# A change to a kernel

A Trainium2 kernel in raw Bass. Each change is traced through the code before it is run; then its result is given, and at the end why.

## The inputs

From the reference program:

~~~python
kernel_name = 'mk_gps_d1_gnn_r8_88e38e'
~~~

The reference program's inputs, by name, type and shape:

~~~text
x: float32 [6250, 256]
src: int32 [200000]
dst: int32 [200000]
L0_gnn_W1: float32 [256, 128]
L0_gnn_b1: float32 [128]
L0_gnn_W2: float32 [128, 1]
L0_gnn_b2: float32 [1]
L0_mix_kln_weight: float32 [8, 1, 32]
L0_mix_kln_bias: float32 [8, 1, 32]
L0_mix_vln_weight: float32 [8, 1, 32]
L0_mix_vln_bias: float32 [8, 1, 32]
L0_ffn_router_w1: float32 [256, 128]
L0_ffn_router_b1: float32 [128]
L0_ffn_router_w2: float32 [128, 6]
L0_ffn_router_b2: float32 [6]
L0_ffn_expert_w1: float32 [6, 256, 256]
L0_ffn_expert_b1: float32 [6, 256]
L0_ffn_expert_w2: float32 [6, 256, 256]
L0_ffn_expert_b2: float32 [6, 256]
L0_ffn_expert_w3: float32 [6, 256, 256]
L0_ffn_expert_b3: float32 [6, 256]
~~~

## The kernel

This version passes the check below. Parts that the changes do not touch are left out, as marked.

~~~python
from contextlib import ExitStack
import numpy as np
import concourse.bass as bass
from concourse import mybir
ALU = mybir.AluOpType
ACT = mybir.ActivationFunctionType
AX = mybir.AxisListType
F32 = mybir.dt.float32
I32 = mybir.dt.int32
U32 = mybir.dt.uint32
P = 128
NODES, DIM = 6250, 256
EDGES = 200000
HID = 128
HEADS = 8
HEAD_DIM = DIM // HEADS
EXPERTS = 6
HALVES = DIM // P
LN_EPS = 1e-5
HEAD_EPS = 1e-5
BLOCKS = -(-NODES // P)
LAST_ROWS = NODES - (BLOCKS - 1) * P
ROW = DIM + 1
LEVELS = 18
# ... lines 25 to 37 stand in the diff
DST_MASK = 2**DST_BITS - 1
BLOCK_SHIFT = DST_BITS + 7
KEY_BASE = 0x38000000
PAD_KEY = float(np.array([KEY_BASE | (BLOCKS * P) << DST_BITS], np.int32).view(np.float32)[0])
CHUNKS = -(-EDGES // P)
GROUP = 11
GROUPS_PER_BLOCK = 3
STEPS_PER_BLOCK = GROUP * GROUPS_PER_BLOCK
STEPS = STEPS_PER_BLOCK * BLOCKS
assert STEPS >= CHUNKS + BLOCKS - 1
# ... lines 48 to 64 left out
    return level not in (TURNED, LEVELS - 1, LEVELS)
# ... lines 66 to 80 left out
def gps_layer(nc, a, out, y_table):
    with ExitStack() as ctx:
        def sb(name, shape, dt=F32):
            return ctx.enter_context(nc.sbuf_tensor(name, shape, dt))
        def sem(name):
            return ctx.enter_context(nc.semaphore(name))
        base = sb("base", [P, BLOCKS, DIM])
# ... lines 88 to 105 left out
        gathered = gath_mem[:, 0:GROUP * ROW].rearrange("p (s n) -> p s n", s=GROUP)
        onehot = sort_mem[:, :].rearrange("p (s n) -> p s n", s=STEPS_PER_BLOCK)
        used = [0]
        def early(n):
            at = used[0]
            used[0] += n
            assert used[0] <= (BLOCKS + 1) * ROW
            return acc_mem[:, at:at + n]
        def slots(t, n=2):
            return t.rearrange("p (s n) -> p s n", s=n)
        xnT = feat_mem[:, :].rearrange("p (h n) -> p h n", h=HALVES)
# ... lines 117 to 127 stand in the diff
        late = [0]
        def after(n):
            at = late[0]
            late[0] += n
            assert late[0] <= HALVES * BLOCKS * P
            return feat_mem[:, at:at + n]
        w1, w2, w3 = (after(EXPERTS * HALVES * DIM).rearrange("p (e h n) -> p e h n", e=EXPERTS, h=HALVES) for _ in range(3))
        x2, xn2, y_acc = after(DIM), after(DIM), after(DIM)
        next_T, this_T = (after(DIM).rearrange("p (h n) -> p h n", h=HALVES) for _ in range(2))
        router_hid = after(P)
        gates_T = after(P)[0:EXPERTS, :]
        h1_T, h2_T = (after(2 * DIM).rearrange("p (s h n) -> p s h n", s=2, h=HALVES) for _ in range(2))
        ident, lane, centre, ones, same_head = (sb(n, [P, P]) for n in ("ident", "lane", "centre", "ones", "same_head"))
        kv = sb("kv", [P, HALVES, P])
        gnn_w1, router_w1 = sb("gnn_w1", [P, HALVES, HID]), sb("router_w1", [P, HALVES, HID])
        gnn_w2, gnn_b1, gnn_b2, router_b1 = (sb(n, [P, 1]) for n in ("gnn_w2", "gnn_b1", "gnn_b2", "router_b1"))
        router_w2, router_b2 = sb("router_w2", [P, EXPERTS]), sb("router_b2", [1, EXPERTS])
        b1, b2 = sb("b1", [P, EXPERTS, HALVES]), sb("b2", [P, EXPERTS, HALVES])
        b3 = sb("b3", [EXPERTS, DIM])
        row_no, row_odd = sb("row_no", [P, 1], I32), sb("row_odd", [P, 1], I32)
        sign = sb("sign", [P, 2])
        bound = sb("bound", [P, BLOCKS + 1], I32)
        below = sb("below", [P, 2, BLOCKS + 1])
        cut = acc_mem[:, used[0]:used[0] + (BLOCKS + 1) * (COLS // P)].rearrange("p (b c) -> p b c", b=BLOCKS + 1)
        used[0] += (BLOCKS + 1) * (COLS // P)
        assert used[0] <= (BLOCKS + 1) * ROW
        counts = sb("counts", [BLOCKS, 8])
        chunk_w, neg_block, acc_w = (sb(n, [BLOCKS, P]) for n in ("chunk_w", "neg_block", "acc_w"))
        upto = sb("upto", [BLOCKS, BLOCKS])
        edge_no = sb("edge_no", [P, STEP_TILES])
        last_block, step_limit, late_block = (sb(n, [BLOCKS, 1]) for n in ("last_block", "step_limit", "late_block"))
        late_flag = sb("late_flag", [1, 1], I32)
# ... lines 160 to 166 stand in the diff
        exp_sum, probs, top, top_i = sb("exp_sum", [P, 2]), sb("probs", [P, 8]), sb("top", [P, 8]), sb("top_i", [P, 8], U32)
        top_f, top_w = sb("top_f", [P, 2]), sb("top_w", [P, 4])
        gate_1, gate_2, gates = (sb(n, [P, EXPERTS]) for n in ("gate_1", "gate_2", "gates"))
        turned = ctx.enter_context(nc.psum_tensor("turned", [P, COLS], F32))
        front = ctx.enter_context(nc.psum_tensor("front", [P, COLS], F32))
# ... lines 172 to 174 left out
        ps_dev = slots(bank(1))
        ps_devT = bank(1).rearrange("p (h n) -> p h n", h=HALVES)
        ps_hid = bank(2)[:, 0:2 * P]
        ps_var = bank(2)[:, 2 * P + BLOCKS:2 * P + BLOCKS + 2 * HEADS]
        ps_z = bank(3)[:, 0:HALVES * (P + 1)].rearrange("p (h n) -> p h n", h=HALVES)
        ps_logit = bank(2)[:, 2 * P:2 * P + BLOCKS]
        ps_z_row = bank(0)[:, 0:DIM].rearrange("p (h n) -> p h n", h=HALVES)
        ps_mix = [front[:, s * MIX_TILES * DIM:(s + 1) * MIX_TILES * DIM].rearrange("p (t n) -> p t n", t=MIX_TILES) for s in range(2)]
        ps_counts = bank(3)[0:BLOCKS, 0:4]
        ps_end = bank(3)[0:BLOCKS, 4:5]
        ps_sum = [turned[:, BANK * i:BANK * i + ROW] for i in range(SUM_BANKS)]
        ps_late = turned[0:1, STEPS:STEPS + 1]
        ps_h1, ps_h2 = (bank(n)[:, 0:DIM].rearrange("p (h n) -> p h n", h=HALVES) for n in range(2))
        ps_y = bank(3)[:, 0:DIM]
        ps_x2T = bank(2)[:, 0:DIM].rearrange("p (h n) -> p h n", h=HALVES)
        ps_b3 = bank(2)[:, 0:DIM]
        ps_router = bank(2)[:, DIM:DIM + P]
        ps_l = bank(2)[:, DIM:DIM + EXPERTS]
# ... lines 193 to 199 stand in the diff
            acc_row_ready pick_ready pick_used picked_ps tables_ready acc_zeroed
            idx_staged slot_free onehot_ready sum_ps sum_added
            late_ready ffn_step ffn_pass x2_var x2_std x2_norm x2T_ps x2T_ready router_ps router_ready logits_ps logit_max_ready
            exp_ready top_diff_ready top_exp_ready gates_ready gatesT_ps gatesT_ready b3_ps this_ready y_begun
            h1_ps h1_ready h2_ps h2_ready ey_ps ey_added row_stored""".split()
        S = {name: sem(name) for name in names}
# ... lines 206 to 221 stand in the diff
            return t[:, half * HALF:(half + 1) * HALF]
        block = ctx.enter_context(nc.Block())
        @block.sync
        def _(sp):
            sp.dma_start(src_in[0:LOAD_ROWS, :], a["src"].rearrange("(p c) -> p c", p=LOAD_ROWS)).then_inc(S["edges_loaded"], 16)
            sp.dma_start(dst_in[0:LOAD_ROWS, :], a["dst"].rearrange("(p c) -> p c", p=LOAD_ROWS)).then_inc(S["edges_loaded"], 16)
            sp.dma_start(base[:, 0:FULL, :], a["x"][0:FULL * P, :].rearrange("(b p) d -> p b d", p=P)).then_inc(S["x_loaded"], 16)
            sp.wait_ge(S["x_zeroed"], 1)
            sp.dma_start(base[0:LAST_ROWS, FULL, :], a["x"][FULL * P:NODES, :]).then_inc(S["x_loaded"], 16)
            sp.dma_start(gnn_w1[:, :, :], a["L0_gnn_W1"].rearrange("(h p) n -> p h n", p=P)).then_inc(S["small_loaded"], 16)
            sp.dma_start(gnn_b1[:, :], a["L0_gnn_b1"].rearrange("(p o) -> p o", o=1)).then_inc(S["small_loaded"], 16)
            sp.dma_start(gnn_w2[:, :], a["L0_gnn_W2"]).then_inc(S["small_loaded"], 16)
            sp.dma_start(gnn_b2[:, :], a["L0_gnn_b2"].partition_broadcast(P)).then_inc(S["small_loaded"], 16)
            sp.dma_start(router_w1[:, :, :], a["L0_ffn_router_w1"].rearrange("(h p) n -> p h n", p=P)).then_inc(S["small_loaded"], 16)
            sp.dma_start(router_b1[:, :], a["L0_ffn_router_b1"].rearrange("(p o) -> p o", o=1)).then_inc(S["small_loaded"], 16)
            sp.dma_start(router_w2[:, :], a["L0_ffn_router_w2"]).then_inc(S["small_loaded"], 16)
            sp.dma_start(router_b2[:, :], a["L0_ffn_router_b2"].rearrange("(o e) -> o e", o=1)).then_inc(S["small_loaded"], 16)
            sp.dma_start(b3[:, :], a["L0_ffn_expert_b3"]).then_inc(S["small_loaded"], 16)
            with nc.allow_non_contiguous_dma(reason="biases and head weights with the feature on the partition, once"):
                for bias, name in ((b1, "L0_ffn_expert_b1"), (b2, "L0_ffn_expert_b2")):
                    for h in range(HALVES):
                        sp.dma_start(bias[:, :, h], a[name][:, h * P:(h + 1) * P].rearrange("e p -> p e")).then_inc(S["small_loaded"], 16)
                for t, name in ((k_col_w, "kln_weight"), (k_col_b, "kln_bias")):
                    for h in range(HALVES):
                        rows = a["L0_mix_" + name].rearrange("g o c -> (g o c)")[h * P:(h + 1) * P]
                        sp.dma_start(t[:, h:h + 1], rows.rearrange("(p o) -> p o", o=1)).then_inc(S["ln_loaded"], 16)
# ... lines 248 to 261 stand in the diff
                    sp.dma_start(w[:, e, :, :], a[name][e].rearrange("(h p) n -> p h n", p=P)).then_inc(S["weights_loaded"], 16)
            def store_all(first):
                with sp.Fori(0, FULL) as b:
                    sp.wait_ge(S["ey_added"], 1 + EXPERTS * (first + b + 1))
                    sp.dma_start(out[bass.ds(b * P, P), :], y_acc).then_inc(S["row_stored"], 16)
                sp.wait_ge(S["ey_added"], 1 + EXPERTS * (first + BLOCKS))
                sp.dma_start(out[FULL * P:NODES, :], y_acc[0:LAST_ROWS, :]).then_inc(S["row_stored"], 16)
                sp.wait_ge(S["row_stored"], 1 + 16 * (first + BLOCKS))
            store_all(0)
            with sp.If(sp.value_load(late_flag[:, :], min_val=0, max_val=1)):
                store_all(BLOCKS)
        @block.gpsimd
        def _(pool):
            nc.gpsimd.memset(base[:, FULL, :], 0.0).then_inc(S["x_zeroed"], 1)
            nc.gpsimd.iota(row_no[:, :], pattern=[[0, 1]], base=0, channel_multiplier=1).then_inc(S["consts"], 1)
            nc.gpsimd.iota(bound[:, :], pattern=[[1, BLOCKS + 1]], base=0, channel_multiplier=0).then_inc(S["consts"], 1)
# ... lines 278 to 281 left out
            nc.gpsimd.iota(step_limit[:, :], pattern=[[0, 1]], base=STEPS_PER_BLOCK + NORM_AT + 1, channel_multiplier=STEPS_PER_BLOCK,
                           allow_small_or_imprecise_dtypes=True).then_inc(S["pool_step"], 1)
            nc.gpsimd.memset(dst_ahead[:, STEPS:TABLE].bitcast(F32), 0.0).then_inc(S["consts"], 1)
            nc.gpsimd.memset(rel_ahead[:, STEPS:TABLE], 0.0).then_inc(S["consts"], 1)
            nc.gpsimd.memset(ln_eps[:, :], LN_EPS).then_inc(S["consts"], 1)
            nc.gpsimd.memset(ones[:, :], 1.0).then_inc(S["consts"], 1)
            nc.gpsimd.memset(neg_block[:, :], -float(P)).then_inc(S["consts"], 1)
            nc.gpsimd.memset(acc_w[:, :], float(ROW)).then_inc(S["consts"], 1)
# ... lines 290 to 295 stand in the diff
                           allow_small_or_imprecise_dtypes=True).then_inc(S["consts"], 1)
            nc.gpsimd.iota(edge_no[:, :], pattern=[[P, STEP_TILES]], base=0, channel_multiplier=1,
                           allow_small_or_imprecise_dtypes=True).then_inc(S["consts"], 1)
            nc.gpsimd.iota(step_no, pattern=[[1, STEPS]], base=0, channel_multiplier=0,
                           allow_small_or_imprecise_dtypes=True).then_inc(S["consts"], 1)
            pool.wait_ge(S["pool_step"], 6)
            nc.gpsimd.affine_select(out=ident[:, :], in_=ident[:, :], compare_op=ALU.not_equal, fill=1.0, base=0,
                                    pattern=[[-1, P]], channel_multiplier=1).then_inc(S["consts"], 1)
            nc.gpsimd.affine_select(out=upto[:, :], in_=upto[:, :], compare_op=ALU.is_ge, fill=0.0, base=0,
                                    pattern=[[1, BLOCKS]], channel_multiplier=-1).then_inc(S["consts"], 1)
            nc.gpsimd.affine_select(out=last_block[:, :], in_=last_block[:, :], compare_op=ALU.not_equal, fill=1.0,
                                    base=-(BLOCKS - 1), pattern=[[0, 1]], channel_multiplier=1).then_inc(S["pool_step"], 1)
            nc.gpsimd.affine_select(out=step_limit[:, :], in_=step_limit[:, :], compare_op=ALU.not_equal, fill=float(2 * STEPS),
                                    base=-(BLOCKS - 1), pattern=[[0, 1]], channel_multiplier=1).then_inc(S["pool_step"], 1)
            pool.wait_ge(S["consts"], N_CONSTS - 1)
            pool.wait_ge(S["pool_step"], 8)
            for h in range(P // HEAD_DIM):
                part = slice(h * HEAD_DIM, (h + 1) * HEAD_DIM)
                nc.gpsimd.memset(same_head[part, part], 1.0).then_inc(S["pool_step"], 1)
                nc.gpsimd.memset(head_mean[part, h:h + 1], 1.0 / (HEAD_DIM - 1)).then_inc(S["pool_step"], 1)
            n = 8 + 2 * (P // HEAD_DIM)
            pool.wait_ge(S["pool_step"], n)
            nc.gpsimd.tensor_scalar(centre[:, :], same_head[:, :], -1.0 / HEAD_DIM, None, ALU.mult).then_inc(S["pool_step"], 1)
            pool.wait_ge(S["pool_step"], n + 1)
            nc.gpsimd.tensor_tensor(centre[:, :], centre[:, :], ident[:, :], ALU.add).then_inc(S["consts"], 1)
            pool.nop().then_inc(S["zed_ready"], 1)
            pool.wait_ge(S["x_stats_ready"], BLOCKS)
            nc.gpsimd.tensor_scalar(x_bias, x_mean_var[:, :, 1], LN_EPS, None, ALU.add).then_inc(S["pool_step"], 1)
            pool.wait_ge(S["pool_step"], n + 2)
            nc.gpsimd.tensor_tensor(x_rstd, x_bias, minus_half[:, :], ALU.pow).then_inc(S["pool_step"], 1)
            pool.wait_ge(S["pool_step"], n + 3)
            nc.gpsimd.tensor_tensor(x_bias, x_mean_var[:, :, 0], x_rstd, ALU.mult).then_inc(S["pool_step"], 1)
            pool.wait_ge(S["pool_step"], n + 4)
            nc.gpsimd.tensor_scalar(x_bias, x_bias, -1.0, None, ALU.mult).then_inc(S["x_norm"], 1)
            n += 4
# ... lines 331 to 345 stand in the diff
            n += SPREAD_LINKS * (PAIRS + 1)
            pool.wait_ge(S["gate_ready"], 1)
            nc.gpsimd.tensor_tensor(y_scale, x_rstd, gate, ALU.mult).then_inc(S["y_params"], 1)
            nc.gpsimd.tensor_tensor(y_bias, x_bias, gate, ALU.mult).then_inc(S["y_params"], 1)
            pool.wait_ge(S["ln_loaded"], 16 * N_MIX_LOADS)
            pool.wait_ge(S["z_copied"], 2)
            for h in range(HALVES):
                last = nc.gpsimd.tensor_scalar(diag_sum[:, h, :], ident[:, :], z_sum[:, h:h + 1], None, ALU.mult)
                last.then_inc(S["diag_ready"], 1)
            nc.gpsimd.tensor_tensor(kw_sum, k_col_w, z_sum, ALU.mult).then_inc(S["pool_step"], 1)
            nc.gpsimd.tensor_tensor(kv_a, kv_a, v_row_w, ALU.mult).then_inc(S["pool_step"], 1)
            nc.gpsimd.tensor_scalar(kv_b, v_row_b, float(NODES), None, ALU.mult).then_inc(S["pool_step"], 1)
            pool.wait_ge(S["z_row_ready"], 1)
            nc.gpsimd.tensor_tensor(z_row, z_row, v_row_w, ALU.mult).then_inc(S["pool_step"], 1)
            pool.wait_ge(S["pool_step"], n + 4)
            nc.gpsimd.tensor_tensor(kv_b, kv_b, z_row, ALU.add).then_inc(S["pool_step"], 1)
            pool.wait_ge(S["pool_step"], n + 5)
            for h in range(HALVES):
                nc.gpsimd.tensor_scalar(kv_a[:, h, :], kv_a[:, h, :], k_col_w[:, h:h + 1], None, ALU.mult).then_inc(S["pool_step"], 1)
                nc.gpsimd.tensor_scalar(kv_b[:, h, :], kv_b[:, h, :], k_col_b[:, h:h + 1], None, ALU.mult).then_inc(S["pool_step"], 1)
                nc.gpsimd.tensor_scalar(z_row[:, h, :], v_row_b[:, h, :], kw_sum[:, h:h + 1], None, ALU.mult).then_inc(S["pool_step"], 1)
            pool.wait_ge(S["pool_step"], n + 5 + 3 * HALVES)
            nc.gpsimd.tensor_tensor(kv_a, kv_a, kv_b, ALU.add).then_inc(S["pool_step"], 1)
            pool.wait_ge(S["pool_step"], n + 6 + 3 * HALVES)
            nc.gpsimd.tensor_tensor(kv_a, kv_a, z_row, ALU.add).then_inc(S["pool_step"], 1)
            pool.wait_ge(S["pool_step"], n + 7 + 3 * HALVES)
            nc.gpsimd.tensor_tensor(kv_a, kv_a, same_head[:, :].unsqueeze(1).broadcast_to([P, HALVES, P]),
                                    ALU.mult).then_inc(S["pool_step"], 1)
            pool.wait_ge(S["pool_step"], n + 8 + 3 * HALVES)
            nc.gpsimd.tensor_scalar(kv_a, kv_a, 1.0 / NODES, None, ALU.mult).then_inc(S["pool_step"], 1)
# ... lines 376 to 398 stand in the diff
            with nc.gpsimd.Fori(0, BLOCKS) as i:
                for g in range(GROUPS_PER_BLOCK):
                    pool.wait_ge(S["idx_staged"], GROUPS_PER_BLOCK * i + g + 1)
                    for start, end in RUNS:
                        pool.wait_ge(S["sum_ps"], STEPS_PER_BLOCK * i + g * GROUP + end + STEPS_PER_BLOCK - GROUP)
                        pool.nop().then_inc(S["slot_free"], 1)
                        for slot in range(start, end):
                            j = g * GROUP + slot
                            nc.gpsimd.indirect_dma_start(
                                out=gathered[:, slot, :], out_offset=None, in_=y_table,
# ... lines 409 to 416 stand in the diff
            act.wait_ge(S["x_loaded"], 32)
            act.wait_ge(S["x_norm"], 1)
            def norm(u, tiles):
                act.wait_ge(S["xT_ps"], u)
                for s in range(tiles):
                    act.wait_ge(S["x_norm"], 1)
                    nc.scalar.activation(xs[:, s, :], base[:, 2 * u + s, :], ACT.Identity, bias=x_bias[:, bass.ds(2 * u + s, 1)],
                                         scale=x_rstd[:, bass.ds(2 * u + s, 1)]).then_inc(S["xs_ready"], 1)
            def keep_turned(u, tiles):
                act.wait_ge(S["xT_ps"], u + 1)
                act.wait_ge(S["dev_ps"], u)
                act.wait_ge(S["xT_filed"], u)
                nc.scalar.activation(xsT[:, :, 0:tiles * P], ps_xT[:, :, 0:tiles * P], ACT.Copy).then_inc(S["xT_ready"], 1)
            def file_turned(u, tiles):
                act.wait_ge(S["xT_ready"], u + 1)
                act.wait_ge(S["x_norm"], 1)
                nc.scalar.activation(xnT[:, :, bass.ds(2 * P * u, tiles * P)], xsT[:, :, 0:tiles * P], ACT.Copy).then_inc(S["xT_filed"], 1)
            def front_round(u):
                tiles, next_tiles, far_tiles = (2 if not isinstance(u, int) or u + k < PAIRS else 1 for k in range(3))
                act.wait_ge(S["devT_ps"], u + 1)
                act.wait_ge(S["var_ps"], u)
                nc.scalar.activation(sqT[:, :, 0:tiles * P], ps_devT[:, :, 0:tiles * P], ACT.Square).then_inc(S["square_ready"], 1)
                act.wait_ge(S["hid_ps"], u + 1)
                nc.scalar.activation(hid[:, 0:tiles * P], ps_hid[:, 0:tiles * P], ACT.Relu, bias=gnn_b1[:, 0:1]).then_inc(S["hid_ready"], 1)
                following = not isinstance(u, int) or u + 1 <= PAIRS
                if following:
                    keep_turned(u + 1, next_tiles)
                act.wait_ge(S["dev_ps"], u + 1)
# ... lines 445 to 451 stand in the diff
                    file_turned(u + 1, next_tiles)
            norm(0, 2)
            keep_turned(0, 2)
            norm(1, 2)
            file_turned(0, 2)
            front_round(0)
# ... lines 458 to 475 stand in the diff
                d = distance(bit)
                for half in range(2):
                    act.wait_ge(half_turned[half], turns_before(level, bit))
                    if d == HALF:
                        if half == 1:
                            nc.scalar.activation(half_view(into, 1), half_view(turned, 1), ACT.Copy).then_inc(upper_copied[1], 1)
                        else:
                            act.nop().then_inc(upper_copied[0], 1)
# ... lines 484 to 503 stand in the diff
            act.wait_ge(S["steps_ps"], 2)
            act.wait_ge(S["chunk_ready"], 1)
            nc.scalar.activation(step_acc, front[0:1, 0:STEPS], ACT.Copy).then_inc(S["acc_row_ready"], 1)
            act.wait_ge(S["picked_ps"], 1)
            nc.scalar.activation(step_rel, front[:, 0:STEPS], ACT.Copy).then_inc(S["tables_ready"], 1)
            def stage(i, g):
                at = slice(g * GROUP, (g + 1) * GROUP)
                act.wait_ge(S["sum_ps"], STEPS_PER_BLOCK * i + GROUP * (g + 1))
                act.wait_ge(S["tables_ready"], 3)
                nc.scalar.activation(step_idx[:, at], dst_ahead[:, bass.ds(STEPS_PER_BLOCK * i + GROUP * g, GROUP)],
                                     ACT.Copy).then_inc(S["idx_staged"], 1)
            def relu(m, slot, ps_done, ps, sb_t, bias, ready):
                act.wait_ge(ps_done, m + 1)
                for h in range(HALVES):
                    nc.scalar.activation(sb_t[:, slot % 2, h, :], ps[:, h, :], ACT.Relu, bias=bias[:, slot, h:h + 1]).then_inc(ready, 1)
# ... lines 519 to 567 left out
        def _(pe):
            pe.nop().then_inc(S["z_summed"], 1)
            pe.nop().then_inc(S["sum_ps"], STEPS_PER_BLOCK)
            pe.wait_ge(S["consts"], N_CONSTS)
            pe.wait_ge(S["small_loaded"], 16 * N_SMALL)
            pe.wait_ge(S["z_zeroed"], 1)
            def turn_rows(u, tiles):
                pe.wait_ge(S["xs_ready"], 2 * u + tiles)
                pe.wait_ge(S["xT_ready"], u)
                for s in range(tiles):
                    for h in range(HALVES):
                        last = nc.tensor.transpose(ps_xT[:, h, s * P:(s + 1) * P], xs[:, s, h * P:(h + 1) * P], ident[:, :])
                last.then_inc(S["xT_ps"], 1)
            def sum_z(u, tiles):
# ... lines 582 to 590 stand in the diff
                width = tiles * P
                if not isinstance(u, int) or u + 1 <= PAIRS:
                    turn_rows(u + 1, next_tiles)
                pe.wait_ge(S["xT_ready"], u + 1)
                pe.wait_ge(S["dev_ready"], u)
# ... lines 596 to 602 stand in the diff
                pe.wait_ge(S["square_ready"], u + 1)
                for s in range(tiles):
                    for h in range(HALVES):
# ... lines 606 to 613 stand in the diff
                    nc.tensor.matmul(ps_logit[:, bass.ds(2 * u + s, 1)], hid[:, s * P:(s + 1) * P], gnn_w2[:, :], start=True, stop=True)
                    for h in range(HALVES):
                        at = s * HEADS + h * heads
# ... lines 617 to 629 stand in the diff
                    nc.tensor.matmul(ps_z_row[:, h, :], ones[:, :], diag_sum[:, h, :], start=True, stop=True).then_inc(S["z_row_ps"], 1)
            def mix(batch):
                if batch == 0:
                    pe.wait_ge(S["kv_final"], 1)
                if batch >= 2:
                    pe.wait_ge(S["mix_done"], batch - 1)
                for t in range(batch * MIX_TILES, min(batch * MIX_TILES + MIX_TILES, BLOCKS)):
                    sums = ps_mix[batch % 2][:, t % MIX_TILES, :]
                    nc.tensor.matmul(sums, ident[:, :], base[:, t, :], start=True, stop=False)
                    for h in range(HALVES):
                        last = nc.tensor.matmul(sums[:, h * P:(h + 1) * P], xnT[:, h, t * P:(t + 1) * P], kv[:, h, :],
                                                start=False, stop=(h == 1))
                last.then_inc(S["mix_ps"], 1)
            def turn(level, bit):
                held = keys[exchanges_before(level, bit) % 2]
                for half in range(2):
                    pe.wait_ge(sorted_half[half], instructions_before(level, bit))
# ... lines 647 to 666 stand in the diff
            last.then_inc(S["counts_ps"], 1)
            pe.wait_ge(S["counts_ready"], 2)
            nc.tensor.matmul(ps_end, upto[:, :], counts[:, 4:5], start=True, stop=True).then_inc(S["ends_ps"], 1)
            pe.wait_ge(S["past_ready"], 2)
            pe.wait_ge(S["mix_done"], MIX_BATCHES)
            for ps, w in ((turned, chunk_w), (front, acc_w)):
                for at in range(0, STEPS, BANK):
                    to = min(at + BANK, STEPS)
                    last = nc.tensor.matmul(ps[:, at:to], w[:, :], past_block[:, at:to], start=True, stop=True)
                last.then_inc(S["steps_ps"], 1)
            pe.wait_ge(S["edges_ready"], 2)
            pe.wait_ge(S["chunk_ready"], 1)
            pe.wait_ge(S["acc_row_ready"], 1)
            picks = 0
            for tile in range(STEP_TILES):
                at, to = tile * P, min(tile * P + P, STEPS)
                sources = [c for c in (tile - 1, tile) if c >= 0]
                for c in sources:
                    chosen = pick[:, picks % PICKS, 0:to - at]
                    picks += 1
                    pe.wait_ge(S["pick_ready"], picks)
                    nc.tensor.matmul(turned[:, at:to], dst_of_edge[:, c * P:c * P + P], chosen, start=(c == sources[0]), stop=(c == tile))
# ... lines 689 to 702 left out
            def first_layer(n, e):
# ... lines 704 to 707 left out
                for o in range(HALVES):
                    for h in range(HALVES):
                        last = nc.tensor.matmul(ps_h1[:, o, :], w1[:, e, h, o * P:(o + 1) * P], this_T[:, h, :],
                                                start=(h == 0), stop=(h == 1))
                last.then_inc(S["h1_ps"], 1)
            def second_layer(m, e):
                pe.wait_ge(S["h2_ready"], HALVES * m + HALVES)
                pe.wait_ge(S["h1_ready"], HALVES * m + 2 * HALVES)
                for o in range(HALVES):
                    for h in range(HALVES):
                        last = nc.tensor.matmul(ps_h2[:, o, :], w2[:, e, h, o * P:(o + 1) * P], h1_T[:, e % 2, h, :],
                                                start=(h == 0), stop=(h == 1))
                last.then_inc(S["h2_ps"], 1)
            def third_layer(m, e):
                pe.wait_ge(S["ey_added"], m + 1)
                pe.wait_ge(S["h2_ready"], HALVES * m + 2 * HALVES)
                for h in range(HALVES):
                    last = nc.tensor.matmul(ps_y, h2_T[:, e % 2, h, :], w3[:, e, h, :], start=(h == 0), stop=(h == 1))
                last.then_inc(S["ey_ps"], 1)
            def pe_round(i, n, steps, experts, lead):
                for j in range(STEPS_PER_BLOCK):
# ... lines 729 to 742 left out
                    if lead and j == TURN_AT:
                        pe.wait_ge(S["x2_norm"], n + 2)
                        pe.wait_ge(S["y_begun"], n + 1)
                        for h in range(HALVES):
                            last = nc.tensor.transpose(ps_x2T[:, h, :], xn2[:, h * P:(h + 1) * P], ident[:, :])
                        last.then_inc(S["x2T_ps"], 1)
                    if lead and j == ROUTER_AT:
                        pe.wait_ge(S["x2T_ready"], n + 2)
                        for h in range(HALVES):
                            last = nc.tensor.matmul(ps_router, router_w1[:, h, :], next_T[:, h, :], start=(h == 0), stop=(h == 1))
# ... lines 753 to 771 left out
        def _(dve):
# ... lines 773 to 802 left out
            def exchange(level, bit, half):
# ... lines 804 to 828 left out
                for t, op in ((0, ALU.min), (1, ALU.max)):
                    if bit == level - 1:
                        last = nc.vector.scalar_tensor_tensor(o[:, :, t, :], sides[1 - r], -1.0, sides[r], ALU.mult, op)
                    else:
                        last = nc.vector.tensor_tensor(o[:, :, t, :], sides[0], sides[1], op)
# ... lines 834 to 852 left out
                nc.vector.tensor_tensor(cut, keys_at, limits, ALU.is_lt).then_inc(S["below_ready"], 1)
                dve.wait_ge(S["below_ready"], 2 * n + 1)
                nc.vector.tensor_reduce(below[:, n, :], cut, AX.X, ALU.add).then_inc(S["below_ready"], 1)
# ... lines 856 to 874 left out
            for tile in range(STEP_TILES):
                at, to = tile * P, min(tile * P + P, STEPS)
# ... lines 877 to 894 left out
            def add_sums(i, j):
                at = STEPS_PER_BLOCK * i + j
# ... lines 897 to 901 left out
            def normalise(n, b, steps, piece):
                links = FFN_LINKS * n + piece
# ... lines 904 to 929 left out
            def route(n, j):
                links = FFN_LINKS * n + N_NORM
# ... lines 932 to 1008 left out
def kernel(**inputs):
# ... lines 1010 to 1018 left out
    y_table = nc.dram_tensor("gated_rows", (BLOCKS * P, ROW), F32, kind="Internal").ap()
# ... lines 1020 to 1022 left out
~~~

## The check

Each version is built for the chip and then run in the instruction-level simulator with its race detector on. The run must end, and the outputs must be finite and agree with the reference within bounds. A version can fail by a data race, a semaphore race, a deadlock, NaN or inf, wrong values, a read of memory that it has not written, or a refusal by the build. The simulator fills memory that was never written with NaN and refuses most reads of bytes that still belong to an earlier tile.

## Change 1, to the kernel above

~~~diff
--- before.py
+++ after.py
@@ -25,13 +25,15 @@
 COLS = 2**LEVELS // P
 HALF = COLS // 2
 TURNED = 7
-FRONT_FIRST = (1, 11)
-FRONT_AT = {8: (11, 14), 9: (14, 17), 10: (17, 20), 11: (20, 22)}
-FRONT_END = 12
-MIX_LEVELS = (15, 16, 17)
+FRONT_FIRST = (1, 7)
+FRONT_AT = {(8, 6): (7, 9), (9, 6): (9, 11), (10, 6): (11, 13), (11, 10): (13, 14), (11, 6): (14, 16), (12, 11): (16, 17),
+            (12, 6): (17, 19), (13, 12): (19, 20), (13, 6): (20, 22)}
+FRONT_END = ((14, 13), (14, 6), (15, 14))
+GATED_AT = {(15, 6): (0, 16), (16, 15): (16, 32), (16, 6): (32, 49)}
+MIX_AT = {(16, 6): (0, 2), (17, 16): (2, 5), (17, 6): (5, 8), (18, 17): (8, 11), (18, 6): (11, 13)}
 MIX_TILES = 4
 MIX_BATCHES = -(-BLOCKS // MIX_TILES)
-Y_TILES = 4
+Y_SLOTS = 4
 LOAD_ROWS = 125
 LOAD_COLS = EDGES // LOAD_ROWS
 DST_BITS = 13
@@ -117,11 +119,12 @@
         x_stats = early(6 * BLOCKS).rearrange("p (b n) -> p b n", n=6)
         x_mean_var = early(2 * BLOCKS).rearrange("p (b n) -> p b n", n=2)
         x_rstd, x_bias, gate, y_scale, y_bias = (early(BLOCKS) for _ in range(5))
-        xs, dev, zed = (slots(early(2 * DIM)) for _ in range(3))
+        xs, dev = (slots(early(2 * DIM)) for _ in range(2))
+        zed = early(2 * HALVES * (P + 1)).rearrange("p (k n) -> p k n", n=P + 1)
         xsT, sqT = (early(2 * DIM).rearrange("p (h n) -> p h n", h=HALVES) for _ in range(2))
         hid = early(2 * P)
-        y_out = early(2 * Y_TILES * ROW).rearrange("p (s t n) -> p s t n", s=2, t=Y_TILES)
-        std, std_eps, over_std = (early(2 * HEADS) for _ in range(3))
+        y_out = slots(early(Y_SLOTS * ROW), Y_SLOTS)
+        var, std, std_eps, over_std = (early(2 * HEADS) for _ in range(4))
         k_col_w, k_col_b, z_sum, kw_sum = (early(HALVES) for _ in range(4))
         v_row_w, v_row_b, z_row, kv_a, kv_b = (early(DIM).rearrange("p (h n) -> p h n", h=HALVES) for _ in range(5))
         diag_sum = early(DIM).rearrange("p (h n) -> p h n", h=HALVES)
@@ -160,7 +163,7 @@
         ln_eps = sb("ln_eps", [P, 1])
         step_idx = sb("step_idx", [P, STEPS_PER_BLOCK], U32)
         minus_half = sb("minus_half", [P, BLOCKS])
-        minus_one, head_eps = (sb(n, [P, 2 * HEADS]) for n in ("minus_one", "head_eps"))
+        minus_one, half_power, head_eps = (sb(n, [P, 2 * HEADS]) for n in ("minus_one", "half_power", "head_eps"))
         head_mean = sb("head_mean", [P, P // HEAD_DIM])
         den, stats, mean_var = sb("den", [P, 2]), sb("stats", [P, 6]), sb("mean_var", [P, 2])
         rstd, logit_max, exp_l = sb("rstd", [P, 2]), sb("logit_max", [P, 1]), sb("exp_l", [P, EXPERTS])
@@ -193,7 +196,7 @@
         ps_gates_T = bank(2)[0:EXPERTS, DIM + P:DIM + 2 * P]
         names = """x_loaded x_zeroed edges_loaded small_loaded ln_loaded consts weights_loaded
             key_step pool_step act_step x_stat x_stats_ready x_norm
-            xs_ready xT_ps xT_ready xT_filed devT_ps square_ready hid_ps hid_ready dev_ps dev_ready var_ps std_ready zed_ready
+            xs_ready xT_ps xT_ready xT_filed devT_ps square_ready hid_ps hid_ready dev_ps dev_ready var_ps var_ready zed_ready
             z_summed z_zeroed z_copied diag_ready z_row_ps z_row_ready kv_final gate_ready y_params y_ready
             mix_ps mix_done
             fields_ready edges_ready below_ready counts_ps counts_ready ends_ps past_ready steps_ps chunk_ready
@@ -206,16 +209,14 @@
         sorted_half = [sem("sorted_half0"), sem("sorted_half1")]
         half_turned = [sem("half_turned0"), sem("half_turned1")]
         upper_copied = [sem("upper_copied0"), sem("upper_copied1")]
-        y_stored = [sem(f"y_stored{s}") for s in range(2)]
+        y_stored = [sem(f"y_stored{s}") for s in range(Y_SLOTS)]
         rows_in = [sem(f"rows_in{i}") for i in range(GROUP)]
-        N_CONSTS = 18
-        SPREAD_LINKS = 2
+        N_CONSTS = 20
+        SPREAD_LINKS = 3
         N_SMALL = 13
         N_MIX_LOADS = 6
         FULL = BLOCKS - 1
         PAIRS = FULL // 2
-        Y_PAIRS = FULL // (2 * Y_TILES)
-        assert 2 * Y_TILES * Y_PAIRS == FULL
         N_NORM, N_ROUTE = 5, 10
         FFN_LINKS = N_NORM + N_ROUTE
         def half_view(t, half):
@@ -248,14 +249,12 @@
             for t, name in ((v_row_w, "vln_weight"), (v_row_b, "vln_bias")):
                 sp.dma_start(t.rearrange("p h n -> p (h n)"),
                              a["L0_mix_" + name].rearrange("g o c -> (g o c)").partition_broadcast(P)).then_inc(S["ln_loaded"], 16)
-            rows = Y_TILES * P
-            with sp.Fori(0, Y_PAIRS) as i:
-                for s in range(2):
-                    sp.wait_ge(S["y_ready"], 2 * i + s + 1)
-                    sp.dma_start(y_table[bass.ds((2 * i + s) * rows, rows), :].rearrange("(t p) n -> p t n", p=P),
-                                 y_out[:, s, :, :]).then_inc(y_stored[s], 16)
-            sp.wait_ge(S["y_ready"], 2 * Y_PAIRS + 1)
-            sp.dma_start(y_table[FULL * P:BLOCKS * P, :], y_out[:, 0, 0, :]).then_inc(y_stored[0], 16)
+            with sp.Fori(0, FULL // Y_SLOTS) as i:
+                for s in range(Y_SLOTS):
+                    sp.wait_ge(S["y_ready"], Y_SLOTS * i + s + 1)
+                    sp.dma_start(y_table[bass.ds((Y_SLOTS * i + s) * P, P), :], y_out[:, s, :]).then_inc(y_stored[s], 16)
+            sp.wait_ge(S["y_ready"], BLOCKS)
+            sp.dma_start(y_table[FULL * P:BLOCKS * P, :], y_out[:, 0, :]).then_inc(y_stored[0], 16)
             sp.wait_ge(S["mix_done"], MIX_BATCHES)
             for w, name in ((w1, "L0_ffn_expert_w1"), (w2, "L0_ffn_expert_w2"), (w3, "L0_ffn_expert_w3")):
                 for e in range(EXPERTS):
@@ -290,6 +289,8 @@
             nc.gpsimd.memset(probs[:, :], -1.0).then_inc(S["consts"], 1)
             nc.gpsimd.memset(minus_half[:, :], -0.5).then_inc(S["consts"], 1)
             nc.gpsimd.memset(minus_one[:, :], -1.0).then_inc(S["consts"], 1)
+            nc.gpsimd.memset(half_power[:, :], 0.5).then_inc(S["consts"], 1)
+            nc.gpsimd.memset(zed, 1.0).then_inc(S["consts"], 1)
             nc.gpsimd.memset(head_mean[:, :], 0.0).then_inc(S["pool_step"], 1)
             nc.gpsimd.memset(head_eps[:, :], HEAD_EPS).then_inc(S["consts"], 1)
             nc.gpsimd.iota(lane[:, :], pattern=[[1, P]], base=0, channel_multiplier=0,
@@ -331,15 +332,19 @@
             def spread(u, tiles, first):
                 links = first + SPREAD_LINKS * u
                 heads = tiles * HEADS
-                by_head = [v[:, 0:tiles, :].rearrange("p s (h c) -> p (s h) c", c=HEAD_DIM) for v in (dev, zed)]
-                pool.wait_ge(S["std_ready"], u + 1)
+                halves = HALVES * tiles
+                of, to = (v.rearrange("p k (h c) -> p k h c", c=HEAD_DIM)
+                          for v in (dev[:, 0:tiles, :].rearrange("p s (h n) -> p (s h) n", n=P), zed[:, 0:halves, 0:P]))
+                by = over_std[:, 0:heads].rearrange("p (k h) -> p k h", k=halves).unsqueeze(3).broadcast_to([P, halves, P // HEAD_DIM, HEAD_DIM])
+                pool.wait_ge(S["var_ready"], u + 1)
+                nc.gpsimd.tensor_tensor(std[:, 0:heads], var[:, 0:heads], half_power[:, 0:heads], ALU.pow).then_inc(S["pool_step"], 1)
+                pool.wait_ge(S["pool_step"], links + 1)
                 nc.gpsimd.tensor_tensor(std_eps[:, 0:heads], std[:, 0:heads], head_eps[:, 0:heads], ALU.add).then_inc(S["pool_step"], 1)
-                pool.wait_ge(S["pool_step"], links + 1)
+                pool.wait_ge(S["pool_step"], links + 2)
                 nc.gpsimd.tensor_tensor(over_std[:, 0:heads], std_eps[:, 0:heads], minus_one[:, 0:heads], ALU.pow).then_inc(S["pool_step"], 1)
-                pool.wait_ge(S["pool_step"], links + 2)
+                pool.wait_ge(S["pool_step"], links + 3)
                 pool.wait_ge(S["z_summed"], u + 1)
-                nc.gpsimd.tensor_tensor(by_head[1], by_head[0], over_std[:, 0:heads].unsqueeze(2).broadcast_to([P, heads, HEAD_DIM]),
-                                        ALU.mult).then_inc(S["zed_ready"], 1)
+                nc.gpsimd.tensor_tensor(to, of, by, ALU.mult).then_inc(S["zed_ready"], 1)
             with nc.gpsimd.Fori(0, PAIRS) as u:
                 spread(u, 2, n)
             spread(PAIRS, 1, n)
@@ -376,23 +381,8 @@
             pool.wait_ge(S["pool_step"], n + 9 + 3 * HALVES)
             nc.gpsimd.tensor_tensor(kv[:, :, :], kv_a, ident[:, :].unsqueeze(1).broadcast_to([P, HALVES, P]),
                                     ALU.add).then_inc(S["kv_final"], 1)
-            def gated(at, s, tiles, sets, rounds, first):
-                links = first + 2 * sets
-                rows = y_out[:, s, 0:tiles, 0:DIM]
-                scale, shift = (v[:, bass.ds(at, tiles)].unsqueeze(2).broadcast_to([P, tiles, DIM]) for v in (y_scale, y_bias))
-                pool.wait_ge(y_stored[s], 1 + 16 * rounds)
-                nc.gpsimd.tensor_tensor(rows, base[:, bass.ds(at, tiles), :], scale, ALU.mult).then_inc(S["pool_step"], 1)
-                nc.gpsimd.tensor_copy(y_out[:, s, 0:tiles, DIM:ROW], gate[:, bass.ds(at, tiles)].unsqueeze(2)).then_inc(S["pool_step"], 1)
-                pool.wait_ge(S["pool_step"], links + 2)
-                nc.gpsimd.tensor_tensor(rows, rows, shift, ALU.add).then_inc(S["y_ready"], 1)
-            pool.wait_ge(S["y_params"], 2)
-            n += 9 + 3 * HALVES
-            with nc.gpsimd.Fori(0, Y_PAIRS) as i:
-                for s in range(2):
-                    gated((2 * i + s) * Y_TILES, s, Y_TILES, 2 * i + s, i, n)
-            gated(FULL, 0, 1, 2 * Y_PAIRS, Y_PAIRS, n)
-            for s in range(2):
-                pool.wait_ge(y_stored[s], 1 + 16 * (Y_PAIRS + (s == 0)))
+            for s in range(Y_SLOTS):
+                pool.wait_ge(y_stored[s], 16 * (FULL // Y_SLOTS + (s == 0)))
             pool.wait_ge(S["mix_done"], MIX_BATCHES)
             pool.wait_ge(S["below_ready"], 4)
             nc.gpsimd.memset(acc_mem[:, :], 0.0).then_inc(S["acc_zeroed"], 1)
@@ -409,8 +399,6 @@
                                 in_offset=bass.IndirectOffsetOnAxis(ap=step_idx[:, j:j + 1], axis=0)).then_inc(rows_in[slot], 16)
         @block.scalar
         def _(act):
-            for s in range(2):
-                act.nop().then_inc(y_stored[s], 1)
             act.nop().then_inc(S["h1_ready"], HALVES)
             act.nop().then_inc(S["h2_ready"], HALVES)
             act.wait_ge(S["small_loaded"], 16 * N_SMALL)
@@ -445,7 +433,7 @@
                 act.wait_ge(S["zed_ready"], u + 1)
                 nc.scalar.activation(dev[:, 0:tiles, :], ps_dev[:, 0:tiles, :], ACT.Copy).then_inc(S["dev_ready"], 1)
                 act.wait_ge(S["var_ps"], u + 1)
-                nc.scalar.activation(std[:, 0:tiles * HEADS], ps_var[:, 0:tiles * HEADS], ACT.Sqrt).then_inc(S["std_ready"], 1)
+                nc.scalar.activation(var[:, 0:tiles * HEADS], ps_var[:, 0:tiles * HEADS], ACT.Copy).then_inc(S["var_ready"], 1)
                 if not isinstance(u, int) or u + 2 <= PAIRS:
                     norm(u + 2, far_tiles)
                 if following:
@@ -458,18 +446,23 @@
             with nc.scalar.Fori(*FRONT_FIRST) as u:
                 front_round(u)
             def finish_front():
-                for u in range(PAIRS - 2, PAIRS + 1):
-                    front_round(u)
                 act.wait_ge(S["z_summed"], 1 + PAIRS + 1)
                 nc.scalar.activation(kv_a, ps_z[:, :, 0:P], ACT.Copy).then_inc(S["z_copied"], 1)
                 nc.scalar.activation(z_sum, ps_z[:, :, P], ACT.Copy).then_inc(S["z_copied"], 1)
                 nc.scalar.activation(gate, ps_logit, ACT.Sigmoid, bias=gnn_b2[:, 0:1]).then_inc(S["gate_ready"], 1)
                 act.wait_ge(S["z_row_ps"], HALVES)
                 nc.scalar.activation(z_row, ps_z_row, ACT.Copy).then_inc(S["z_row_ready"], 1)
+            def gated(t):
+                s = t % Y_SLOTS
+                act.wait_ge(S["y_params"], 2)
+                if t >= Y_SLOTS:
+                    act.wait_ge(y_stored[s], 16 * (t // Y_SLOTS))
+                nc.scalar.activation(y_out[:, s, 0:DIM], base[:, t, :], ACT.Identity, bias=y_bias[:, t:t + 1], scale=y_scale[:, t:t + 1])
+                nc.scalar.activation(y_out[:, s, DIM:ROW], gate[:, t:t + 1], ACT.Copy).then_inc(S["y_ready"], 1)
             def keep_mixed(batch):
                 at, to = batch * MIX_TILES, min(batch * MIX_TILES + MIX_TILES, BLOCKS)
                 act.wait_ge(S["mix_ps"], batch + 1)
-                act.wait_ge(S["y_ready"], -(-to // Y_TILES))
+                act.wait_ge(S["y_ready"], to)
                 nc.scalar.activation(base[:, at:to, :], ps_mix[batch % 2][:, 0:to - at, :], ACT.Copy).then_inc(S["mix_done"], 1)
             def copy_upper(level, bit):
                 into = keys[exchanges_before(level, bit) % 2]
@@ -484,20 +477,20 @@
                         continue
                     pairs_in, pairs_out = (half_view(t, half).rearrange("p (g t d) -> p g t d", t=2, d=d) for t in (turned, into))
                     nc.scalar.activation(pairs_out[:, :, 1, :], pairs_in[:, :, 1, :], ACT.Copy).then_inc(upper_copied[half], 1)
-            mixed = 0
             for level in range(TURNED + 1, LEVELS + 1):
                 for bit in (level - 1, TURNED - 1):
                     copy_upper(level, bit)
-                    if level in MIX_LEVELS:
-                        keep_mixed(mixed)
-                        keep_mixed(mixed + 1)
-                        mixed += 2
-                if level in FRONT_AT:
-                    with nc.scalar.Fori(*FRONT_AT[level]) as u:
-                        front_round(u)
-                if level == FRONT_END:
-                    finish_front()
-            keep_mixed(mixed)
+                    if (level, bit) in FRONT_AT:
+                        with nc.scalar.Fori(*FRONT_AT[level, bit]) as u:
+                            front_round(u)
+                    if (level, bit) in FRONT_END:
+                        front_round(PAIRS - 2 + FRONT_END.index((level, bit)))
+                    if (level, bit) == FRONT_END[-1]:
+                        finish_front()
+                    for t in range(*GATED_AT.get((level, bit), (0, 0))):
+                        gated(t)
+                    for batch in range(*MIX_AT.get((level, bit), (0, 0))):
+                        keep_mixed(batch)
             for n, t in enumerate((dst_of_edge, src_of_edge)):
                 act.wait_ge(S["fields_ready"], n + 1)
                 nc.scalar.activation(t, t.bitcast(I32), ACT.Copy).then_inc(S["edges_ready"], 1)
@@ -582,9 +575,8 @@
                 pe.wait_ge(S["zed_ready"], 1 + u + 1)
                 for s in range(tiles):
                     for h in range(HALVES):
-                        part = zed[:, s, h * P:(h + 1) * P]
-                        nc.tensor.matmul(ps_z[:, h, 0:P], part, part, start=False, stop=False, skip_group_check=True)
-                        last = nc.tensor.matmul(ps_z[:, h, P:P + 1], part, ones[:, 0:1], start=False, stop=False, skip_group_check=True)
+                        part = zed[:, HALVES * s + h, :]
+                        last = nc.tensor.matmul(ps_z[:, h, :], part[:, 0:P], part, start=False, stop=False, skip_group_check=True)
                 last.then_inc(S["z_summed"], 1)
             def front_round(u):
                 tiles, next_tiles = (2 if not isinstance(u, int) or u + k < PAIRS else 1 for k in range(2))
@@ -596,7 +588,7 @@
                 for h in range(HALVES):
                     last = nc.tensor.matmul(ps_devT[:, h, 0:width], centre[:, :], xsT[:, h, 0:width], start=True, stop=True)
                 last.then_inc(S["devT_ps"], 1)
-                pe.wait_ge(S["std_ready"], u)
+                pe.wait_ge(S["var_ready"], u)
                 for h in range(HALVES):
                     last = nc.tensor.matmul(ps_hid[:, 0:width], gnn_w1[:, h, :], xsT[:, h, 0:width], start=(h == 0), stop=(h == 1))
                 last.then_inc(S["hid_ps"], 1)
@@ -606,8 +598,6 @@
                         last = nc.tensor.matmul(ps_dev[:, s, h * P:(h + 1) * P], xsT[:, h, s * P:(s + 1) * P], centre[:, :],
                                                 start=True, stop=True)
                 last.then_inc(S["dev_ps"], 1)
-                if not isinstance(u, int) or u:
-                    sum_z(u - 1, 2)
                 pe.wait_ge(S["hid_ready"], u + 1)
                 heads = P // HEAD_DIM
                 for s in range(tiles):
@@ -617,13 +607,13 @@
                         last = nc.tensor.matmul(ps_var[:, at:at + heads], sqT[:, h, s * P:(s + 1) * P], head_mean[:, :], start=True,
                                                 stop=True)
                 last.then_inc(S["var_ps"], 1)
+                if not isinstance(u, int) or u:
+                    sum_z(u - 1, 2)
             turn_rows(0, 2)
             front_round(0)
             with nc.tensor.Fori(*FRONT_FIRST) as u:
                 front_round(u)
             def finish_front():
-                for u in range(PAIRS - 2, PAIRS + 1):
-                    front_round(u)
                 sum_z(PAIRS, 1)
                 pe.wait_ge(S["diag_ready"], HALVES)
                 for h in range(HALVES):
@@ -647,20 +637,18 @@
                     for at in range(half * HALF, (half + 1) * HALF, P):
                         last = nc.tensor.transpose(turned[:, at:at + P], held[:, at:at + P], ident[:, :])
                     last.then_inc(half_turned[half], 1)
-            mixed = 0
             for level in range(TURNED + 1, LEVELS + 1):
                 for bit in (level - 1, TURNED - 1):
                     turn(level, bit)
-                    if level in MIX_LEVELS:
-                        mix(mixed)
-                        mix(mixed + 1)
-                        mixed += 2
-                if level in FRONT_AT:
-                    with nc.tensor.Fori(*FRONT_AT[level]) as u:
-                        front_round(u)
-                if level == FRONT_END:
-                    finish_front()
-            mix(mixed)
+                    if (level, bit) in FRONT_AT:
+                        with nc.tensor.Fori(*FRONT_AT[level, bit]) as u:
+                            front_round(u)
+                    if (level, bit) in FRONT_END:
+                        front_round(PAIRS - 2 + FRONT_END.index((level, bit)))
+                    if (level, bit) == FRONT_END[-1]:
+                        finish_front()
+                    for batch in range(*MIX_AT.get((level, bit), (0, 0))):
+                        mix(batch)
             pe.wait_ge(S["below_ready"], 4)
             for n, (which, at) in enumerate(((0, 0), (0, 1), (1, 1))):
                 last = nc.tensor.matmul(ps_counts[:, n:n + 1], below[:, which, at:at + BLOCKS], ones[:, 0:1], start=True, stop=True)
~~~

### Trace

**Step 1. Hunks in order.**
- Constants: front rounds, gating and mixing are spread over (level, bit); four `y_out` slots.
- `early`: `zed` becomes [P,4,129]; `y_out` [P,4,257]; `var` added.
- `half_power` [P,16] added in SBUF.
- `std_ready` becomes `var_ready`; four `y_stored`; `N_CONSTS` 20; `SPREAD_LINKS` 3.
- SP: one store per block, 4 slots.
- Pool: two memsets, `spread` takes the root, `gated` removed, `y_stored` waits lose their 1.
- ACT: the `y_stored` nops go, `Copy` into `var`, `gated` added, `keep_mixed` waits for `to`, new level loop.
- PE: `sum_z` uses one 129-column matmul and moves behind `var_ps`; new level loop with `MIX_AT`.

**Step 2. Sizes and coverage.** `BLOCKS`=49, `FULL`=48, `PAIRS`=24, `COLS`=2048. The `early` space shrinks: `y_out` goes from 2056 to 1028 words, `zed` from 512 to 516, `var` adds 16. Front rounds: 0, 1-6, 7-8, 9-10, 11-12, 13, 14-15, 16, 17-18, 19, 20-21, then 22, 23, 24 from `FRONT_END`. Each occurs once, in order, on both engines. Gating covers 0..48. Mixing covers 0-1, 2-4, 5-7, 8-10, 11-12, which is 13 batches.

**Step 3. Is the ones column of `zed` written in time?** `memset(zed, 1.0)` increments `consts`, and PE waits for `N_CONSTS`. Two increments were added and the constant rose by two. `spread` writes only `0:P`, so column 128 stays 1. `part[:, 0:P]` against `part` gives the product and the column sum, 129 columns per half and 258 words in bank 3. `start=False` over the zeroed bank gives the same sum whether or not the bits are set.

**Step 4. Spread links and operands.** For u=0 the pow makes links+1, the add links+2, the reciprocal links+3, each waited for. For u=24 `links` is first+72, and the total is 75 = `SPREAD_LINKS * (PAIRS + 1)`. The operand shape is [P,4,4,32], three free dimensions, which fits the 3-D layout the Trainium skill (DVE scalar operands) names for `s3s3d3_tt`; that this holds for Pool is an inference. Index k=2s+h matches `at = s * HEADS + h * heads`. Padding rows give var 0, root 0, reciprocal of 1e-5 finite, times zero. No GpSimd operand lies in PSUM.

**Step 5. Can `var`, `dev` or `over_std` be overwritten early?** ACT in round u waits `zed_ready` u+1, which is the end of `spread(u-1)`, before writing `dev` and then `var`. Pool's next write of `over_std` follows `var_ready` u+1, hence that same wait. The three buffers are covered.

**Step 6. Does moving `sum_z` make a cycle?** In round 5, `sum_z(4)` waits `zed_ready` 6, from `spread(4)`, which needs `var_ready` 5 and `z_summed` 5, that is `sum_z(3)` in round 4. ACT's `var` copy of round 5 needs `var_ps` 6, now issued before `sum_z(4)`. All edges point back. Bank 2 stays guarded: PE waits `var_ready` u before `ps_hid` and `hid_ready` u+1 before the logit and variance matmuls.

**Step 7. Gated rows.** t=0..3 need no store wait. t=4 waits `y_stored[0]` >= 16; t=24 waits 96; t=48 waits 192, the 12 loop stores of slot 0. SP waits `y_ready` 4i+s+1 and lastly 49. Pool waits 208 for slot 0 and 192 for the rest. Only one store per slot semaphore is in flight, so the counts cannot be mixed. The first activation has no increment; the skill's engine pages call ScalarE a strict FIFO, and the second activation's completion carries `y_ready`. `y_bias`, `y_scale` are ordered by `y_params` 2, and that chain passes `gate_ready`, so the read of `gate` is ordered too.

**Step 8. Mixing while sorting.** Batch 0 waits `kv_final`, which follows `z_row_ready` and so ACT's reads of `ps_z`, `ps_logit` and `ps_z_row`. Batch 4 waits `mix_done` 3, made by `keep_mixed(2)` at the same (17,16), after `copy_upper`, whose turn PE has already issued. ACT reads `base` in `gated` before any `keep_mixed`, and `y_ready` >= `to` holds. No deadlock appears.

**Step 9. What follows the last batches on PE?** At (18,6) PE runs `turn`, `mix(11)`, `mix(12)`. `mix(12)` waits `mix_done` >= 11, which proves `keep_mixed(10)` only. PE then has `pe.wait_ge(S["below_ready"], 4)` and writes `ps_counts = bank(3)[0:BLOCKS, 0:4]`. Batch 11 is odd and lies in `front[:, 1024:2048]`, banks 2 and 3. `bank` is in lines left out; its uses beside `ps_sum` in `turned`, and the zones of `ps_mix`, place it on `front`. So `ps_counts` is columns 1536..1539, which `keep_mixed(11)` reads.

**Step 10. Does `below_ready` 4 imply `mix_done` 12?** Formerly `keep_mixed(11)` stood at (17,6), ahead of `copy_upper(18, ...)` on ACT. DVE's final exchanges depend on `upper_copied` of level 18, so `below_ready` then came after that read. Only batch 12, in banks 0-1, was left outside, harmless for bank 3. Now `keep_mixed(11)` stands after `copy_upper(18, 6)`, ACT's last input to the sort. ACT's next signal, `edges_ready`, is waited for by PE only after the counts. The printed DVE lines for `below` wait only on `below_ready`; lines 834 to 852 are partly unseen. Pool waits `mix_done` and `below_ready` separately, and PE's `mix_done` 13 wait comes after `ps_counts` and `ps_end`, which agrees with no implied order.

**Step 11. Effect.** PE's write to bank 3 and ACT's read of the same bytes in partitions 0-48 have no chain between them. The Trainium skill's PSUM page asks for a semaphore guard per bank and quadrant. In time the remaining exchanges probably put the read first, so values could well be right, but order by duration is not order for a race detector.

**Step 12. Weighing.** Coverage, link counts, slot counts and the ones column hold. The first open access is `ps_counts` against `keep_mixed(11)`: the move from level 17 to (18,6) took away the ordering through `upper_copied`, and no printed wait replaces it. The expected first failure is a data race in front bank 3; the remaining doubt is a wait in the left-out DVE lines.

Verdict before the run: it fails with a data race (chance of passing: 22 in 100).

### Result

The version failed with a data race.

~~~text
PsumBankConflict: PSUM bank conflict (core 0): PE WRITE(front) and the earlier Activation READ(front) both use PSUM bank 7, partitions 0-31, and nothing orders them: the earlier instruction is Activation instruction #356 and engine PE is only synchronized with Activation instructions through #355.
Prior Instruction I-1560 : ACT Activation wait:S[y_ready]>=48 out=[dt.float32@base_set+11264:[[12544, 128], [1, 1024]]] in=[dt.float32@front_set+1024:[[2048, 128], [1, 1024]], 0, 1, 0] func=ActivationFunctionType.Copy  update:S[mix_done]++1
Current Instruction I-3134 :  PE Matmult wait:S[below_ready]>=4 out=[dt.float32@front_set+1536:[[2048, 49], [1, 1]]] in=[dt.float32@ones_set:[[128, 128], [1, 1]], dt.float32@below_set:[[100, 128], [1, 49]]] start_tensor_calc=True stop_tensor_calc=True tile_size=(128, 64) tile_position=(0, 0) 
~~~

## Trying a fix

Steps 9 and 10 found it: I-3134, waiting only for `below_ready` 4, writes `ps_counts` at front column 1536 while I-1560, `keep_mixed(11)`, reads `front_set+1024` for 1024 columns. Engine PE is synchronized through Activation #355, one short of #356. PE must wait for `mix_done` before that write.

~~~diff
--- before.py
+++ after.py
@@ -650,4 +650,5 @@
                     for batch in range(*MIX_AT.get((level, bit), (0, 0))):
                         mix(batch)
+            pe.wait_ge(S["mix_done"], MIX_BATCHES)
             pe.wait_ge(S["below_ready"], 4)
             for n, (which, at) in enumerate(((0, 0), (0, 1), (1, 1))):
@@ -657,5 +658,4 @@
             nc.tensor.matmul(ps_end, upto[:, :], counts[:, 4:5], start=True, stop=True).then_inc(S["ends_ps"], 1)
             pe.wait_ge(S["past_ready"], 2)
-            pe.wait_ge(S["mix_done"], MIX_BATCHES)
             for ps, w in ((turned, chunk_w), (front, acc_w)):
                 for at in range(0, STEPS, BANK):
~~~

The moved wait puts every `keep_mixed` read before `ps_counts`, `ps_end` and the step tables. It cannot close a cycle: ACT needs only `mix_ps` 13 and `y_ready` 49 for its last batch, and PE has issued `mix(12)` by then. All 13 increments of `mix_done` are counted and no space changes. The remaining risk is a later fault, in left-out lines or in the values, that this race hid. Chance of passing: 85 in 100.

The patched version passed the check.

The run confirms that waiting for all 13 copies before `ps_counts` removes the conflict, and that no second fault was hidden behind it; the patched version was not run on a chip. The patch cures the fault and keeps the whole change. Twelve copies would cover bank 3, so the counts give up their overlap with copy 12. That copy was awaited before the step tables anyway. No other printed place needs mending.

## Why change 1 failed

The rule is that a write to a PSUM bank must be ordered, directly or through a chain of waits, after another engine's last read of that bank in the same partitions. The detector applies it by bank and partitions. The PSUM page of the Trainium skill agrees: a TensorE write and a ScalarE access to one bank and quadrant at the same time raise `PSUM_COLLISION`, and colliding reads mostly return wrong data.

Before the change the sort gave that cover: batches 10 and 11 were copied at (17, 6), before `copy_upper(18, ...)` on ACT, so `below_ready` covered them. The DVE links of that chain lie in left-out lines; that the original passes the check agrees with it.

The copy of batch 11 can come out wrong on a chip if the two overlap; whether timing brings that about is not run.

The trace in hindsight. The forecast of a data race was right. Steps 9 and 10 decided it, and both hold on the point that counts.

Two small slips stand in step 10. It says "ACT's next signal, `edges_ready`": the next signals are the `mix_done` increments of copies 11 and 12, which PE awaited too late. It says "Only batch 12, in banks 0-1": that batch holds one tile, columns 0 to 255, bank 0 alone.

Step 9 inferred that `bank` lies on `front`; the message confirms it. Step 10 left the unseen DVE lines open; the message shows that they add no order. Step 4 inferred that the operand is legal on Pool; this version was built, and the patched version passed. Step 11's guess that the read comes first in time is not run on a chip.

To carry over. When PSUM evacuations move later on their engine past the signals that feed another engine's chain, recheck for each reuse of those banks whether the writer's waits still cover the last evacuation, rather than an instruction just before it.
